# A change to a kernel

A Trainium2 kernel in raw Bass. Each change is traced through the code before it is run; then its result is given, and at the end why.

## The kernel

This version passes the check below. Parts that the changes do not touch are left out, as marked.

~~~python
from contextlib import ExitStack
import concourse.bass as bass
from concourse import mybir
F32 = mybir.dt.float32
I32 = mybir.dt.int32
BF16 = mybir.dt.bfloat16
ALU = mybir.AluOpType
ACT = mybir.ActivationFunctionType
AXIS = mybir.AxisListType
def build_tower(nc, dense, ids, tables, w_top1, b_top1, w_top2, b_top2, w_top3, w1, b1, w2, b2, out, gram_rows):
    B, DC = dense.shape
    NF = len(tables)
    K = tables[0].shape[1]
    H = w1.shape[0]
    N1, N2 = w_top1.shape[1], w_top2.shape[1]
    P = 128
    Q = P // K
    BT = P // Q
    UB = BT // 2
    TILES = B // P
    C1, C2 = N1 // P, N2 // P
    GA, GT = 8, 10
    T0 = 2 * GA
    assert NF == 2 * GA + GT and K == 32 and H == P
    RUNS = [(17, 2, 1), (21, 3, 2)]
    PICKED = [f + step * i for f, n, step in RUNS for i in range(n)]
    NX, CH, PARTS = len(PICKED), 8, 3
    XP = tables[PICKED[0]].shape[0] // CH
    assert all(tables[f].shape[0] == XP * CH for f in PICKED) and XP <= P
    GATHERED_T = [f for f in range(T0, NF) if f not in PICKED]
    DG = 5
    DR = DG * DC
    def n_pairs(n):
        return n * (n + 1) // 2
    R_AA, R_UU = 0, n_pairs(GA)
    R_TT = 2 * n_pairs(GA)
    R_ONE = R_TT + n_pairs(GT)
    R1 = R_ONE + 1
    assert R1 == P
    N_AU = GA * GA
    R2 = N_AU + T0
    RS = R1 + R2
    L1, L2 = 1 + NF, GT + 1
    QS = NF + 2
    X_T = R1
    X_AU = X_T + T0 * GT
    RW = X_AU + N_AU
    NC2 = GT // 2
    NV = NF + NC2
    G0 = 7 * T0
    G1 = N_AU + 3 * T0
    assert RW <= 512 and 2 * N_AU == P and (GT - 7) * T0 == G1 - N_AU
    WA, WT = GA // 2 - 1, GT // 2 - 1
    S_U = GA + WA
    S_T = 2 * S_U
    SLOTS = S_T + GT + WT
    UNITS = 4
    with ExitStack() as ctx:
        def sb(name, shape, dt=F32):
            return ctx.enter_context(nc.sbuf_tensor(name, shape, dt))
        def ps(name):
            return ctx.enter_context(nc.psum_tensor(name, [P, 512], F32))
        def sem(name):
            return ctx.enter_context(nc.semaphore(name))
# ... lines 65 to 67 left out
        m1 = early[:, 0:L1 * P]
        m2 = early[:, L1 * P:(L1 + NC2) * P]
        ms = early[:, (L1 + NC2) * P:(L1 + NC2 + GT) * P]
        pairs = sb("pairs", [P, UNITS, UB, RS])
        odd = pairs[:, UNITS // 2:].rearrange("p u b r -> p (u b r)")
        ids_first = odd[0:XP, 0:2 * NX * P]
        hot_first = odd[0:XP, 2 * NX * P:2 * NX * P + NX * CH * P // 2].bitcast(BF16)
        parts = sb("parts", [XP, PARTS, NX * CH * K])
        row_i = sb("row_i", [XP, CH], I32)
        row_f = sb("row_f", [XP, CH])
        ids_f = sb("ids_f", [P, NX, TILES])
        ids_t = sb("ids_t", [NX * TILES, P])
        block_e = sb("block_e", [P, UNITS, UB, Q, QS])
        cin = sb("cin", [P, NF * RW])[:]
        ids_rest = cin[0:XP, 0:(TILES - 2) * NX * P]
        hot_rest = cin[0:XP, (TILES - 2) * NX * P:(TILES - 2) * NX * P + NX * CH * P // 2].bitcast(BF16)
        w1_sym = sb("w1_sym", [P, RW])[:]
        gw_rows = sb("gw_rows", [P, G0 + G1])[:]
        cubic_w = sb("cubic_w", [P, NV, H])
        w2_raw = cubic_w[:].rearrange("p v h -> p (v h)")[:, 0:NF * H]
        gram_w = sb("gram_w", [P, 3, H])
        gram = sb("gram", [P, 2, P])
        rows_e = sb("rows_e", [P, 2, NF * K])
        emb_t = sb("emb_t", [P, SLOTS, BT])
        wt1 = sb("wt1", [P, 2, N1])
        wt2 = sb("wt2", [P, C1, N2])
# ... lines 94 to 101 left out
        dense_w = sb("dense_w", [DR, 2, N1], BF16)
        later = sb("later", [DR, 2])
        dense_rest = z_sb[:].rearrange("p c b -> p (c b)")
        assert TILES * DC <= P
        w_dense = acts[0:DC].rearrange("p c b -> p (c b)")[:, 0:N1]
        w_repeat = acts[0:DC].rearrange("p c b -> p (c b)")[:, N1:N1 + DR]
        w_words = [cin[0:DR, 6400 + i * N1:6400 + (i + 1) * N1] for i in range(4)]
        assert 2 * DR <= X_AU - X_T and TILES <= GT and 6400 + 4 * N1 <= NF * RW
        y_sb = sb("y_sb", [1, 2, P])
        ids_all = sb("ids_all", [P, TILES, NF], I32)
        ident = sb("ident", [P, P])
        bias1 = sb("bias1", [P, C1])
        bias2 = sb("bias2", [P, C2])
        bias_in = sb("bias_in", [P, 2])
        bias_z = sb("bias_z", [P, 1])
        ring = [ps(f"ring{i}") for i in range(4)]
        z_bank, hot_p = ps("z_bank"), ps("hot_p")
        z2_bank, z1_bank = z_bank[:, 0:P], z_bank[:, P:2 * P]
        h2_bank = ps("h2_bank")
        emb_p = ps("emb_p")
        t_p = hot_p[:, 0:GT * BT]
        def view(base, off, *dims):
            return bass.AP(base.tensor, base.offset + off, [list(base.ap[0])] + [list(d) for d in dims])
        HIGH = 1
        def upper_half(words, *dims):
            return view(words.bitcast(BF16), HIGH, *[[2 * step, n] for step, n in dims])
        upper = parts[:].rearrange("p j r -> p (j r)").bitcast(BF16)
        BIG = 1
        def upper_part(j):
            return view(upper, j * NX * CH * K * 2 + BIG, [2, NX * CH * K])
        pairs_flat = [pairs[:, u].rearrange("p b r -> p (b r)") for u in range(UNITS)]
        block_flat = [block_e[:, u].rearrange("p b q f -> p (b q f)") for u in range(UNITS)]
        emb = emb_t[:].rearrange("p s b -> p (s b)")
        ids_in, w1_in, w2_in, b_in = sem("ids_in"), sem("w1_in"), sem("w2_in"), sem("b_in")
        dense_in, w_dense_in, mlp_in = sem("dense_in"), sem("w_dense_in"), sem("mlp_in")
        raw_in, ids_out = sem("raw_in"), sem("ids_out")
# ... lines 138 to 141 left out
        ident0, ident_ready, row_ready = sem("ident0"), sem("ident_ready"), sem("row_ready")
# ... lines 143 to 146 left out
        consts, split, hot_ready, picked = sem("consts"), sem("split"), sem("hot_ready"), sem("picked")
        dense_parts, w_ready, w_left = sem("dense_parts"), sem("w_ready"), sem("w_left")
        w_repeated = sem("w_repeated")
# ... lines 150 to 152 left out
        odd_zeroed, w_copied, w_parts = sem("odd_zeroed"), sem("w_copied"), sem("w_parts")
        z_ready, h2_ready, y_ready = sem("z_ready"), sem("h2_ready"), sem("y_ready")
        F_IDS = 0
        F_SPREAD = F_IDS + 1
        F_DENSE = F_SPREAD + -(-2 * NX // 4)
        F_W2T = F_DENSE + 4
        F_GW = F_W2T + -(-NF // 4)
        F_CIN = F_GW + 1
        W_AU, W_T = X_AU + N_AU - R1, X_AU - R1
        CIN = [(f, 2, W_AU) for f in range(0, T0, 2)] + [(f, min(3, NF - f), W_T) for f in range(T0, NF, 3)]
        F_CIN_A, F_CIN_U, F_CW = F_CIN + GA // 2, F_CIN + GA, F_CIN + len(CIN)
        F_M0 = F_CW + -(-NV // 4)
        HALF = 6
        F_T1 = F_M0 + 2 * HALF
        PER_TILE = 2 * HALF + C1
        def half_fill(k, h):
            return F_M0 + h * HALF if k == 0 else F_T1 + (k - 1) * PER_TILE + h * (HALF + C1)
        def layer1_fill(k):
            return F_T1 + k * PER_TILE + (HALF if k < TILES - 1 else 0)
        def half_end(k, h):
            return half_fill(k, h) + HALF
        PLAN = [(1, 0, 4), (1, 4, 4), (2, 0, 8), (1, 8, 4), (1, 12, 4), (2, 8, 8)]
        assert len(PLAN) == HALF
        CW = [*range(T0, NF), *range(NF, NV), *range(T0)]
        EMB_AU, EMB = 5, 8
        MADE_AU, MADE_T = 5, 2
        MADE_H0, MADE = MADE_AU + MADE_T, 2 * (MADE_AU + MADE_T) + Q
        DIAG = 3 * Q
        N_INIT = Q + 1
        N_CONSTS = 1 + len(RUNS)
        N_W1, N_GW = 21, 3
        N_FOLD, N_FOLD_T, N_FOLD_CROSS = 35, 16, 17
        WARM_UP = (8, 2, 4)
        N_UNUSED, N_DENSE = 4, 6
        N_SPLIT, N_RUNS = PARTS - 1, len(RUNS)
        def rotations(n, d):
            if d == 0:
                return [(0, n, 0)]
            if 2 * d == n:
                return [(0, d, 0)]
            return [(0, n - d, 0), (n - d, d, n)]
        def batch(k):
            return slice(k * P, (k + 1) * P)
        def diagonal(source, at, u, h, q, c0, n):
            lanes = slice(q * K, (q + 1) * K)
            return (view(block_flat[u][lanes], q * QS + 1 + c0, [Q * QS, UB], [1, n]),
                    view(source[lanes], at * BT + h * UB, [1, UB], [BT, n]))
        ids_rows = gram_rows.rearrange("i l b -> (i l) b")[GT * T0:GT * T0 + NX * TILES, :]
        def spread_ids(engine, k, dst):
            src = bass.AP(ids_rows.tensor, ids_rows.offset + k * P, [[0, XP], [TILES * P, NX], [1, P]])
            engine.dma_start(dst.rearrange("p (x s) -> p x s", s=P), src).then_inc(ids_spread[k], 16)
        block = ctx.enter_context(nc.Block())
        @block.sync
        def _(sp):
            sp.dma_start(ids_all[:], ids.rearrange("(t p) f -> p t f", p=P)).then_inc(ids_in, 16)
            sp.dma_start(w_dense, w_top1[2 * P:2 * P + DC, :]).then_inc(w_dense_in, 16)
            sp.dma_start(w1_raw, w1.rearrange("h i j -> h (i j)")).then_inc(w1_in, 16)
            sp.dma_start(bias_in[:, 0:1], b1.rearrange("(h a) -> h a", a=1)).then_inc(b_in, 16)
            sp.dma_start(bias_in[:, 1:2], b2.rearrange("(h a) -> h a", a=1)).then_inc(b_in, 16)
            for x, f in enumerate(PICKED):
                sp.dma_start(parts[:, 0, x * CH * K:(x + 1) * CH * K],
                             tables[f].rearrange("(p c) k -> p (c k)", c=CH)).then_inc(raw_in, 16)
            sp.wait_ge(drained, F_IDS + 1)
            sp.dma_start(ids_rows, ids_t[:]).then_inc(ids_out, 16)
            sp.dma_start(wt1[:, 0:2, :], w_top1[0:2 * P, :].rearrange("(c p) n -> p c n", p=P)).then_inc(mlp_in, 16)
            sp.dma_start(wt2[:], w_top2.rearrange("(c p) n -> p c n", p=P)).then_inc(mlp_in, 16)
            with nc.allow_non_contiguous_dma(reason="small vectors onto the partitions"):
                sp.dma_start(wt3[:], w_top3.rearrange("(c p) a -> p (c a)", p=P)).then_inc(mlp_in, 16)
                sp.dma_start(bias1[:], b_top1.rearrange("(c p) -> p c", p=P)).then_inc(mlp_in, 16)
                sp.dma_start(bias2[:], b_top2.rearrange("(c p) -> p c", p=P)).then_inc(mlp_in, 16)
            rows = gram_rows.rearrange("i l b -> (i l) b")
            singles = rows[0:GT * T0, :].rearrange("(t s) b -> s t b", s=T0)
            def store(k):
                sp.wait_ge(y_ready, k + 1)
                sp.dma_start(out[batch(k), :].rearrange("b a -> a b"), y_sb[:, k % 2, :]).then_inc(y_out[k % 2], 16)
            sp.wait_ge(ids_out, 16)
            for k in range(TILES):
                sp.wait_ge(drained, half_end(k, 1))
                sp.dma_start(singles, ms[N_AU:R2].rearrange("p (t b) -> p t b", b=P)).then_inc(gram_out, 16)
                sp.wait_ge(gram_out, k * 16 + 16)
                sp.dma_start(gram[0:G0, 0, :], rows[0:G0, :]).then_inc(gram_in, 16)
                sp.dma_start(gram[N_AU:G1, 1, :], rows[G0:GT * T0, :]).then_inc(gram_in, 16)
                if k + 2 < TILES:
                    spread_ids(sp, k + 2, ids_rest[:, k * NX * P:(k + 1) * NX * P])
                if k:
                    store(k - 1)
            store(TILES - 1)
            for slot in range(2):
                sp.wait_ge(y_out[slot], TILES // 2 * 16)
        @block.gpsimd
        def _(pool):
            nc.gpsimd.memset(ident[:], 0.0).then_inc(ident0, 1)
            pool.wait_ge(ident0, 1)
            nc.gpsimd.affine_select(out=ident[:], in_=ident[:], pattern=[[-1, P]], compare_op=ALU.not_equal,
                                    fill=1.0, base=0, channel_multiplier=1).then_inc(ident_ready, 1)
            nc.gpsimd.iota(row_i[:], pattern=[[1, CH]], base=0, channel_multiplier=CH).then_inc(row_ready, 1)
            pool.wait_ge(ids_in, 16)
            for k in range(TILES):
                for f in [*range(T0), *GATHERED_T]:
                    if k >= 2 and f == 0:
                        pool.wait_ge(emb_ready, (k - 2) * EMB + EMB_AU)
                    if k >= 2 and f == T0:
                        pool.wait_ge(emb_ready, (k - 2) * EMB + EMB)
                    nc.gpsimd.indirect_dma_start(
                        out=rows_e[:, k % 2, f * K:(f + 1) * K], out_offset=None, in_=tables[f],
                        in_offset=bass.IndirectOffsetOnAxis(ap=ids_all[:, k, f:f + 1], axis=0),
                    ).then_inc(gathered[k % 2][0 if f < T0 else 1], 16)
        @block.vector
        def _(dve):
            def add(dst, a, b, signal):
                nc.vector.tensor_tensor(dst, a, b, ALU.add).then_inc(signal, 1)
            def copy(dst, src, signal):
                nc.vector.tensor_copy(dst, src).then_inc(signal, 1)
            def dense_rows_parts():
                words = dense_rows[:].rearrange("p t c -> p (t c)")
                left = [dense_rest[:, i * P:i * P + TILES * DC] for i in range(2)]
                at = T0 * RW + R1
                dve.wait_ge(dense_in, 16)
                nc.vector.memset(view(cin, at + 9 * DC, [RW, TILES], [1, DC]), 0.0).then_inc(dense_parts, 1)
                nc.vector.tensor_tensor(left[0], words, upper_half(words, (1, TILES * DC)),
                                        ALU.subtract).then_inc(dense_parts, 1)
                copy(view(cin, at, [RW, TILES], [3 * DC, 3], [1, DC]),
                     upper_half(words, (DC, TILES), (0, 3), (1, DC)), dense_parts)
                dve.wait_ge(dense_parts, 2)
                nc.vector.tensor_tensor(left[1], left[0], upper_half(left[0], (1, TILES * DC)),
                                        ALU.subtract).then_inc(dense_parts, 1)
                copy(view(cin, at + DC, [RW, TILES], [3 * DC, 3], [1, DC]),
                     upper_half(left[0], (DC, TILES), (0, 3), (1, DC)), dense_parts)
                dve.wait_ge(dense_parts, 4)
                copy(view(cin, at + 2 * DC, [RW, TILES], [3 * DC, 3], [1, DC]),
                     view(left[1], 0, [DC, TILES], [0, 3], [1, DC]), dense_parts)
            def dense_weights_left():
                words, first, rest, second = w_words
                dve.wait_ge(w_copied, 1)
                dve.wait_ge(w_ready, 3)
                nc.vector.scalar_tensor_tensor(first, upper_half(words, (1, N1)), later[:, 0:1], words, ALU.mult,
                                               ALU.add).then_inc(w_left, 1)
                nc.vector.tensor_tensor(rest, words, upper_half(words, (1, N1)), ALU.subtract).then_inc(w_left, 1)
                dve.wait_ge(w_left, 2)
                nc.vector.scalar_tensor_tensor(second, upper_half(rest, (1, N1)), later[:, 1:2], rest, ALU.mult,
                                               ALU.add).then_inc(w_left, 1)
            nc.vector.memset(block_e[:, 0], 0.0).then_inc(zeroed, 1)
            dve.wait_ge(ids_in, 16)
            x = 0
            for f, n, step in RUNS:
                copy(ids_f[:, x:x + n, :], view(ids_all[:].rearrange("p t f -> p (t f)"), f, [step, n], [NF, TILES]), consts)
                x += n
            dve.wait_ge(row_ready, 1)
            copy(row_f[:], row_i[:], consts)
            dense_rows_parts()
            dve.wait_ge(consts, N_CONSTS)
            for c, row in enumerate((3 * DC, DC)):
                nc.vector.tensor_scalar(later[:, c:c + 1], row_f[0:DR, 0:1], float(row * CH), -1.0, ALU.is_ge,
                                        ALU.mult).then_inc(w_ready, 1)
            dve.wait_ge(ident_ready, 1)
            copy(view(w_repeat, 0, [DC, DG], [1, DC]), view(ident[0:DC, :], 0, [0, DG], [1, DC]), w_ready)
            nc.vector.memset(block_e[:, 1], 0.0).then_inc(zeroed, 1)
            dve.wait_ge(w1_in, 16)
            dve.wait_ge(b_in, 32)
# ... lines 312 to 323 left out
            add(view(w1_sym, X_AU, [GA, GA], [1, GA]), view(w1_raw, GA, [NF, GA], [1, GA]),
                view(w1_raw, GA * NF, [1, GA], [NF, GA]), w1_ready)
            nc.vector.tensor_scalar(bias_z[:], bias_in[:, 1:2], float(K), None, ALU.mult).then_inc(bias_ready, 1)
            dve.wait_ge(w1_ready, N_W1)
            copy(view(gw_rows, 0, [T0, 7], [1, T0]), view(w1_sym, X_T, [1, 7], [GT, T0]), gw_ready)
# ... lines 329 to 331 left out
            FOLD_AA_U = (R_AA, GA, 0, 1, GA, GA, X_AU, GA, 1)
            FOLD_T = (R_AA, GA, 0, 2, T0, GT, X_T, GT, 1)
            FOLD_UU_A = (R_UU, GA, GA, 1, 0, GA, X_AU, 1, GA)
            FOLD_TT = (R_TT, GT, T0, 1, 0, T0, X_T, 1, GT)
            def cells_unused():
                for row, n, f0 in ((R_AA, GA, 0), (R_UU, GA, GA), (R_TT, GT, T0)):
                    nc.vector.memset(view(cin, f0 * RW + row, [RW, n], [1, n_pairs(n)]), 0.0).then_inc(no_cells, 1)
                nc.vector.memset(view(cin, R_ONE, [RW, NF]), 0.0).then_inc(no_cells, 1)
            def fold(row, n, f0, groups, l0, nl, x0, xi, xl):
                for d in range(n // 2 + 1):
                    for i, m, wrap in rotations(n, d):
                        j = i + d - wrap
                        dst = view(cin, l0 * RW + row + d * n + i, [n_pairs(n), groups], [RW, nl], [1, m])
                        of_i, of_j = (view(cin, (f0 + outer) * RW + x0 + other * xi,
                                           [GA * (RW + xi), groups], [xl, nl], [RW + xi, m])
                                      for outer, other in ((i, j), (j, i)))
                        if d == 0:
                            copy(dst, of_i, folded)
                        else:
                            add(dst, of_i, of_j, folded)
            def fold_cross():
                add(view(cross, 0, [N_AU, GT], [GA, GA], [1, GA]),
                    view(cin, GA * RW + X_T, [1, GT], [GT, GA], [RW, GA]),
                    view(cin, X_T + GA * GT, [1, GT], [RW, GA], [GT, GA]), folded)
            def fold_weights():
                dve.wait_ge(drained, F_CIN_A)
                fold(*FOLD_AA_U)
                dve.wait_ge(drained, F_CIN_U)
                fold(*FOLD_T)
                fold_cross()
                fold(*FOLD_UU_A)
                dve.wait_ge(drained, F_CW)
                fold(*FOLD_TT)
            def ones_row(tile):
                at = tile * 2 * UB * RS + R_ONE
                nc.vector.memset(view(pairs[:].rearrange("p u b r -> p (u b r)"), at, [RS, 2 * UB]),
                                 1.0).then_inc(init_ready, 1)
            def ones(tile):
                dve.wait_ge(odd_zeroed if tile else zeroed, UNITS // 2)
                blocks = block_e[:, 2 * tile:2 * tile + 2].rearrange("p u b q f -> p (u b q f)")
                for q in range(Q):
                    nc.vector.memset(view(blocks[q * K:(q + 1) * K], q * QS, [Q * QS, 2 * UB], [QS - 1, 2]),
                                     1.0).then_inc(init_ready, 1)
                ones_row(tile)
                dve.wait_ge(init_ready, (tile + 1) * N_INIT)
            def split_tables():
                dve.wait_ge(raw_in, NX * 16)
                for j in range(PARTS - 1):
                    if j:
                        dve.wait_ge(split, j)
                    nc.vector.tensor_tensor(parts[:, j + 1, :], parts[:, j, :], upper_part(j),
                                            ALU.subtract).then_inc(split, 1)
            def one_hot(k):
                if k == 0:
                    dve.wait_ge(consts, N_CONSTS)
                    dve.wait_ge(drained, F_DENSE)
                elif k == 1:
                    dve.wait_ge(ring_full, F_M0)
                else:
                    dve.wait_ge(ids_spread[k], 16)
                src, j = (ids_first, k) if k < 2 else (ids_rest, k - 2)
                dst = hot_rest if k else hot_first
                for c in range(CH):
                    nc.vector.tensor_scalar(dst[:, c * NX * P:(c + 1) * NX * P], src[:, j * NX * P:(j + 1) * NX * P],
                                            row_f[:, c:c + 1], None, ALU.is_equal).then_inc(hot_ready, 1)
            def add_parts(k):
                dve.wait_ge(hot_full, k + 1)
                x = 0
                for f, n, step in RUNS:
                    nc.vector.tensor_reduce(
                        view(rows_e[:, k % 2, :], f * K, [step * K, n], [1, K]),
                        view(hot_p[:], x * PARTS * K, [PARTS * K, n], [1, K], [K, PARTS]),
                        AXIS.X, ALU.add).then_inc(picked, 1)
                    x += n
            def transposed(k, dst, f, n):
                nc.vector.transpose(dst, rows_e[:, k % 2, f * K:(f + n) * K]).then_inc(emb_ready, 1)
            def slots(s, n):
                return view(emb, s * BT, [1, n * BT])
            def product(bank, u, at, a, b, *dims):
                dst = view(pairs_flat[u], at, [RS, UB], *[[d, n] for d, _, _, n in dims])
                in0 = view(bank, a, [1, UB], *[[x * BT, n] for _, x, _, n in dims])
                in1 = view(emb, b, [1, UB], *[[y * BT, n] for _, _, y, n in dims])
                nc.vector.tensor_tensor(dst, in0, in1, ALU.mult).then_inc(pairs_ready, 1)
            def transpose_au(k):
                dve.wait_ge(gathered[k % 2][0], (k // 2 + 1) * 16 * T0)
                if k:
                    dve.wait_ge(pairs_ready, k * MADE)
                    dve.wait_ge(diag_ready, k * DIAG)
                transposed(k, slots(0, GA), 0, GA)
                transposed(k, slots(S_U, GA), GA, GA)
                transposed(k, emb_p[:, 0:T0 * BT], 0, T0)
                transposed(k, slots(GA, WA), 0, WA)
                transposed(k, slots(S_U + GA, WA), GA, WA)
                dve.wait_ge(emb_ready, k * EMB + EMB_AU)
# ... lines 426 to 440 left out
            def transpose_t(k):
                dve.wait_ge(gathered[k % 2][1], (k // 2 + 1) * 16 * len(GATHERED_T))
                dve.wait_ge(picked, (k + 1) * N_RUNS)
                transposed(k, slots(S_T, GT), T0, GT)
                transposed(k, t_p, T0, GT)
                transposed(k, slots(S_T + GT, WT), T0, WT)
                dve.wait_ge(emb_ready, k * EMB + EMB)
            def products_t(k, h):
                u = k % 2 * 2 + h
                half = GT // 2
                product(t_p, u, R_TT, h * UB, S_T * BT + h * UB, (GT, 0, 1, half), (1, 1, 1, GT))
                product(t_p, u, R_TT + half * GT, h * UB, (S_T + half) * BT + h * UB, (1, 1, 1, half))
                if h == 1:
                    for q in range(Q):
                        copy(*diagonal(t_p, 0, u, h, q, T0, GT), pairs_ready)
            def make_tile(k):
                transpose_au(k)
                products_au(k, 0)
                add_parts(k)
                transpose_t(k)
                products_t(k, 0)
                products_au(k, 1)
                products_t(k, 1)
            one_hot(0)
            ones(0)
            cells_unused()
            split_tables()
            fold_weights()
            make_tile(0)
            one_hot(1)
            dense_weights_left()
            dve.wait_ge(hot_ready, 2 * CH)
            ones(1)
            for k in range(1, TILES):
                make_tile(k)
                if k + 1 < TILES:
                    one_hot(k + 1)
        @block.tensor
        def _(pe):
            def warm_up(n):
                for _ in range(n):
                    nc.tensor.matmul(z1_bank, ident[:], ident[:], start=True, stop=True)
            def ring_bank(n):
                if n >= 4:
                    pe.wait_ge(drained, n - 3)
                return ring[n % 4]
            pe.wait_ge(ident_ready, 1)
            warm_up(WARM_UP[0])
            pe.wait_ge(consts, N_CONSTS)
            nc.tensor.transpose(ring[F_IDS][0:NX * TILES, 0:P], ids_f[:].rearrange("p x t -> p (x t)"),
                                ident[:]).then_inc(ring_full, 1)
            warm_up(WARM_UP[1])
            for n in range(F_SPREAD, F_DENSE):
                bank = ring_bank(n)
                pe.wait_ge(drained, F_IDS + 1)
                for c, i in enumerate(range((n - F_SPREAD) * 4, min((n - F_SPREAD) * 4 + 4, 2 * NX))):
                    k, x = divmod(i, NX)
                    mm = nc.tensor.matmul(bank[0:XP, c * P:(c + 1) * P],
                                          view(ident[0:NX * TILES, :], x * TILES + k, [0, XP]), ids_t[:],
                                          start=True, stop=True)
                mm.then_inc(ring_full, 1)
            pe.wait_ge(dense_parts, N_DENSE)
            for n in range(4):
                bank = ring_bank(F_DENSE + n)
                for i in range(4):
                    c, k = n // 2, n % 2 * 4 + i
                    mm = nc.tensor.transpose(bank[0:DR, i * P:(i + 1) * P],
                                             view(cin, (T0 + k) * RW + R1 + c * DR, [1, DR]), ident[:])
                mm.then_inc(ring_full, 1)
            pe.wait_ge(w_dense_in, 16)
            pe.wait_ge(w_ready, 3)
            nc.tensor.matmul(h2_bank[0:DR, 0:N1], w_repeat, w_dense, start=True, stop=True).then_inc(w_repeated, 1)
            warm_up(WARM_UP[2])
            pe.wait_ge(w2_in, 16)
            w2v = w2_raw.rearrange("h (i l) -> h i l", l=NF)
            for n in range(F_W2T, F_GW):
                bank = ring_bank(n)
                for c, f in enumerate(range((n - F_W2T) * 4, min((n - F_W2T) * 4 + 4, NF))):
                    mm = nc.tensor.transpose(bank[:, c * H:(c + 1) * H], w2v[:, :, f], ident[:])
                mm.then_inc(ring_full, 1)
            pe.wait_ge(gw_ready, N_GW)
            bank = ring_bank(F_GW)
            nc.tensor.transpose(bank[:, 0:H], w1_sym[:, 0:R1], ident[:])
            nc.tensor.transpose(bank[0:G0, H:2 * H], gw_rows[:, 0:G0], ident[:])
            nc.tensor.transpose(bank[0:G1, 2 * H:3 * H], gw_rows[:, G0:G0 + G1], ident[:]).then_inc(ring_full, 1)
            pe.wait_ge(drained, F_GW)
            for n, (f0, fields, cols) in enumerate(CIN):
                bank = ring_bank(F_CIN + n)
                for c in range(fields):
                    mm = nc.tensor.matmul(bank[:, c * cols:(c + 1) * cols], w2_t[:, (f0 + c) * H:(f0 + c + 1) * H],
                                          w1_sym[:, R1:R1 + cols], start=True, stop=True)
                mm.then_inc(ring_full, 1)
            def pick_rows(k):
                if k == 0:
                    pe.wait_ge(split, N_SPLIT)
                pe.wait_ge(hot_ready, (k + 1) * CH)
                if k:
                    pe.wait_ge(picked, k * N_RUNS)
                    pe.wait_ge(pairs_ready, k * MADE)
                hot = hot_rest if k else hot_first
                for x in range(NX):
                    for c in range(CH):
                        mm = nc.tensor.matmul(hot_p[:, x * PARTS * K:(x + 1) * PARTS * K],
                                              hot[:, (c * NX + x) * P:(c * NX + x + 1) * P],
                                              view(upper, (x * CH + c) * K * 2 + BIG, [NX * CH * K * 2, PARTS], [2, K]),
                                              start=(c == 0), stop=(c == CH - 1))
                mm.then_inc(hot_full, 1)
            def moments(k, h):
                u = k % 2 * 2 + h
                pe.wait_ge(diag_ready, 2 * Q if k == 0 and h == 0 else k * DIAG + DIAG)
                pe.wait_ge(pairs_ready, k * MADE + (MADE, MADE_H0)[h == 0])
                for s, (stationary, b0, nb) in enumerate(PLAN):
                    bank = ring_bank(half_fill(k, h) + s)
                    r0, rows, f0, cols = (0, R1, 0, L1) if stationary == 1 else (R1, R2, 1 + T0, L2)
                    for b in range(b0, b0 + nb):
                        to = (b - b0) * Q * cols
                        mm = nc.tensor.matmul(bank[0:rows, to:to + Q * cols], pairs[:, u, b, r0:r0 + rows],
                                              view(block_flat[u], b * Q * QS + f0, [QS, Q], [1, cols]),
                                              start=True, stop=True)
                    mm.then_inc(ring_full, 1)
            def cubic_weights():
                for n in range(F_CW, F_M0):
# ... lines 563 to 582 left out
            def sums(k):
                pe.wait_ge(drained, half_end(k, 1))
                for c, v in enumerate(CW):
                    rhs = m1[:, (1 + v) * P:(2 + v) * P] if v < NF else m2[:, (v - NF) * P:(v - NF + 1) * P]
                    mm = nc.tensor.matmul(z2_bank[:, 0:P], cubic_w[:, c, :], rhs, start=(c == 0), stop=(c == NV - 1))
                nc.tensor.matmul(z1_bank[:, 0:P], gram_w[:, 0, :], m1[:, 0:P], start=True, stop=False)
                pe.wait_ge(gram_in, k * 32 + 32)
                nc.tensor.matmul(z1_bank[:, 0:P], gram_w[0:G0, 1, :], gram[0:G0, 0, :], start=False, stop=False)
                nc.tensor.matmul(z1_bank[:, 0:P], gram_w[0:G1, 2, :], gram[0:G1, 1, :],
                                 start=False, stop=True).then_inc(z_full, 1)
            def layer1(k):
                if k == 0:
                    pe.wait_ge(w_parts, 2)
                for m in range(C1):
                    bank = ring_bank(layer1_fill(k) + m)
                    cols = slice(m * P, (m + 1) * P)
                    for g in range(2):
                        nc.tensor.matmul(bank[:, 0:P], dense_w[:, g, cols], dense_t[:, g, batch(k)],
                                         start=(g == 0), stop=False)
                    pe.wait_ge(z_ready, k * 2 + 1)
                    nc.tensor.matmul(bank[:, 0:P], wt1[:, 1, cols], z_sb[:, 1, :], start=False, stop=False)
                    pe.wait_ge(z_ready, k * 2 + 2)
                    nc.tensor.matmul(bank[:, 0:P], wt1[:, 0, cols], z_sb[:, 0, :],
                                     start=False, stop=True).then_inc(ring_full, 1)
            def layer2(k):
                for m in range(C2):
                    for c in range(C1):
                        if m == 0:
                            pe.wait_ge(drained, layer1_fill(k) + c + 1)
                        mm = nc.tensor.matmul(h2_bank[:, m * P:(m + 1) * P], wt2[:, c, m * P:(m + 1) * P],
                                              h1_sb[:, c, :], start=(c == 0), stop=(c == C1 - 1))
                mm.then_inc(h2_full, 1)
            def layer3(k):
                pe.wait_ge(h2_ready, k * C2 + C2)
                for c in range(C2):
                    mm = nc.tensor.matmul(h2_bank[0:1, C2 * P:(C2 + 1) * P], wt3[:, c:c + 1], h2_sb[:, c, :],
                                          start=(c == 0), stop=(c == C2 - 1))
                mm.then_inc(y_full, 1)
            pick_rows(0)
            pe.wait_ge(no_cells, N_UNUSED)
            cubic_weights()
            pe.wait_ge(init_ready, N_INIT)
            moments(0, 0)
            moments(0, 1)
            pick_rows(1)
            sums(0)
            pe.wait_ge(init_ready, 2 * N_INIT)
            pe.wait_ge(mlp_in, 16 * 5)
            for k in range(1, TILES):
                moments(k, 0)
# ... lines 633 to 643 left out
        def _(act):
            act.dma_start(w2_raw, w2.rearrange("h i l -> h (i l)")).then_inc(w2_in, 16)
            act.dma_start(dense_rows[:], dense.rearrange("(t p) c -> p t c", p=P)).then_inc(dense_in, 16)
            def drain(n, dst, rows, cols):
                act.wait_ge(ring_full, n + 1)
                nc.scalar.activation(dst, ring[n % 4][0:rows, 0:cols], ACT.Copy).then_inc(drained, 1)
            act.wait_ge(ident_ready, 1)
            def zero_blocks(u):
                dst = block_flat[u].rearrange("p (a b) -> p a b", b=P)
                nc.scalar.activation(dst, view(ident[:], 0, [0, UB * Q * QS // P], [1, P]), ACT.Copy,
                                     scale=0.0).then_inc(odd_zeroed, 1)
            zero_blocks(2)
            drain(F_IDS, ids_t[:], NX * TILES, P)
            for n in range(F_SPREAD, F_DENSE):
                at = (n - F_SPREAD) * 4 * P
                cols = min(4 * P, 2 * NX * P - at)
                drain(n, ids_first[:, at:at + cols], XP, cols)
            for n in range(4):
                drain(F_DENSE + n, dense_t[:, n // 2, n % 2 * 4 * P:(n % 2 + 1) * 4 * P], DR, 4 * P)
            zero_blocks(3)
            for n in range(F_W2T, F_GW):
                at = (n - F_W2T) * 4 * H
                cols = min(4 * H, NF * H - at)
                drain(n, w2_t[:, at:at + cols], P, cols)
            act.wait_ge(ring_full, F_GW + 1)
            nc.scalar.activation(gram_w[:, 0, :], ring[F_GW % 4][:, 0:H], ACT.Copy)
            nc.scalar.activation(gram_w[0:G0, 1:3, :].rearrange("p c h -> p (c h)"), ring[F_GW % 4][0:G0, H:3 * H],
                                 ACT.Copy).then_inc(drained, 1)
            for n, (f0, fields, cols) in enumerate(CIN):
                drain(F_CIN + n, view(cin, f0 * RW + R1, [RW, fields], [1, cols]), P, fields * cols)
            def diagonals_au(k, h):
                act.wait_ge(emb_ready, k * EMB + 2)
                for q in range(Q):
                    lanes = slice(q * K, (q + 1) * K)
                    nc.scalar.activation(
                        view(block_flat[k % 2 * 2 + h][lanes], q * QS + 1, [Q * QS, UB], [GA, 2], [1, GA]),
                        view(emb[lanes], h * UB, [1, UB], [S_U * BT, 2], [BT, GA]), ACT.Copy).then_inc(diag_ready, 1)
            def diagonals_t(k):
                act.wait_ge(emb_ready, k * EMB + EMB_AU + 1)
                for q in range(Q):
                    nc.scalar.activation(*diagonal(emb, S_T, k % 2 * 2, 0, q, T0, GT), ACT.Copy).then_inc(diag_ready, 1)
            def moments(k, h):
                for s, (stationary, b0, nb) in enumerate(PLAN):
                    n = half_fill(k, h) + s
                    bank = ring[n % 4]
                    act.wait_ge(ring_full, n + 1)
                    at = h * UB + b0
                    to, blocks = [BT, Q], [1, nb]
                    if stationary == 1:
                        nc.scalar.activation(view(m1, at, to, [P, L1], blocks),
                                             view(bank[:], 0, [L1, Q], [1, L1], [Q * L1, nb]),
                                             ACT.Copy).then_inc(drained, 1)
                        continue
                    low = slice(0, N_AU)
                    for odd in range(2):
                        nc.scalar.activation(view(m2[odd * N_AU:(odd + 1) * N_AU], at, to, [P, NC2], blocks),
                                             view(bank[low], odd, [L2, Q], [2, NC2], [Q * L2, nb]), ACT.Copy)
                    nc.scalar.activation(view(gram[low].rearrange("p c b -> p (c b)"), P + at, to, blocks),
                                         view(bank[low], GT, [L2, Q], [Q * L2, nb]), ACT.Copy)
                    nc.scalar.activation(view(ms[N_AU:R2], at, to, [P, GT], blocks),
                                         view(bank[N_AU:R2], 0, [L2, Q], [1, GT], [Q * L2, nb]),
                                         ACT.Copy).then_inc(drained, 1)
            def sums(k):
                act.wait_ge(z_full, k + 1)
                nc.scalar.activation(z_sb[:, 1, :], z2_bank[:, 0:P], ACT.Identity, bias=bias_z[:]).then_inc(z_ready, 1)
                nc.scalar.activation(z_sb[:, 0, :], z1_bank[:, 0:P], ACT.Copy).then_inc(z_ready, 1)
            def layer1(k):
                for m in range(C1):
                    n = layer1_fill(k) + m
                    act.wait_ge(ring_full, n + 1)
                    nc.scalar.activation(h1_sb[:, m, :], ring[n % 4][:, 0:P], ACT.Relu,
                                         bias=bias1[:, m:m + 1]).then_inc(drained, 1)
            def layer2(k):
                act.wait_ge(h2_full, k + 1)
                for m in range(C2):
                    nc.scalar.activation(h2_sb[:, m, :], h2_bank[:, m * P:(m + 1) * P], ACT.Relu,
                                         bias=bias2[:, m:m + 1]).then_inc(h2_ready, 1)
            def layer3(k):
                act.wait_ge(y_full, k + 1)
                if k >= 2:
                    act.wait_ge(y_out[k % 2], k // 2 * 16)
                nc.scalar.activation(y_sb[:, k % 2, :], h2_bank[0:1, C2 * P:(C2 + 1) * P],
                                     ACT.Copy).then_inc(y_ready, 1)
            cw = cubic_w[:].rearrange("p v h -> p (v h)")
            def drain_weights(n):
                at = (n - F_CW) * 4 * H
                cols = min(4 * H, NV * H - at)
                drain(n, cw[:, at:at + cols], P, cols)
            for n in range(F_CW, F_M0 - 4):
                drain_weights(n)
            act.wait_ge(init_ready, N_INIT)
            diagonals_au(0, 0)
            drain_weights(F_M0 - 4)
            diagonals_t(0)
            for n in range(F_M0 - 3, F_M0):
                drain_weights(n)
            diagonals_au(0, 1)
            act.wait_ge(w_repeated, 1)
            nc.scalar.activation(w_words[0], h2_bank[0:DR, 0:N1], ACT.Copy).then_inc(w_copied, 1)
            moments(0, 0)
            moments(0, 1)
            act.wait_ge(w_left, 3)
            for g in range(2):
                nc.scalar.activation(dense_w[:, g, :], upper_half(w_words[1 + 2 * g], (1, N1)),
                                     ACT.Copy).then_inc(w_parts, 1)
            act.wait_ge(bias_ready, 1)
            act.wait_ge(mlp_in, 16 * 5)
            for k in range(1, TILES):
                diagonals_au(k, 0)
# ... lines 753 to 766 left out
_TABLES = [f"tbl_{f}" for f in range(26)]
_INS = ["dense_ctx", "ids"] + _TABLES + ["W_top1", "b_top1", "W_top2", "b_top2", "W_top3",
                                         "L0_rec_W1", "L0_rec_b1", "L0_rec_W2", "L0_rec_b2"]
def kernel(**inputs):
# ... lines 771 to 776 left out
    for name in _INS:
        a = _np.ascontiguousarray(inputs[name])
        arrays[f"in_{name}_dram"] = a
        aps[name] = nc.dram_tensor(f"in_{name}_dram", a.shape, _mybir.dt.from_np(a.dtype), kind="ExternalInput").ap()
    out = nc.dram_tensor("out_0_dram", (inputs["dense_ctx"].shape[0], 1), _mybir.dt.float32, kind="ExternalOutput").ap()
    gram_rows = nc.dram_tensor("gram_rows", (13, 26, 128), _mybir.dt.float32, kind="Internal").ap()
# ... lines 783 to 788 left out
~~~

## The check

Each version is built for the chip and then run in the instruction-level simulator with its race detector on. The run must end, and the outputs must be finite and agree with the reference within bounds. A version can fail by a data race, a semaphore race, a deadlock, NaN or inf, wrong values, a read of memory that it has not written, or a refusal by the build. The simulator fills memory that was never written with NaN and refuses most reads of bytes that still belong to an earlier tile.

## Change 1, to the kernel above

~~~diff
--- before.py
+++ after.py
@@ -22,11 +22,17 @@
     GA, GT = 8, 10
     T0 = 2 * GA
     assert NF == 2 * GA + GT and K == 32 and H == P
-    RUNS = [(17, 2, 1), (21, 3, 2)]
+    RUNS = [(17, 2, 1), (21, 3, 2), (19, 1, 1)]
     PICKED = [f + step * i for f, n, step in RUNS for i in range(n)]
-    NX, CH, PARTS = len(PICKED), 8, 3
+    NX, CH, CH_LAST, PARTS = len(PICKED), 8, 10, 3
+    CHUNKS = [CH] * (NX - 1) + [CH_LAST]
     XP = tables[PICKED[0]].shape[0] // CH
-    assert all(tables[f].shape[0] == XP * CH for f in PICKED) and XP <= P
+    assert all(tables[f].shape[0] == XP * n for f, n in zip(PICKED, CHUNKS)) and XP <= P
+    CHUNK0 = [x * CH for x in range(NX)]
+    N_CHUNKS = sum(CHUNKS)
+    HOTS = N_CHUNKS * P
+    def hot_at(x, c):
+        return (c * (NX - 1) + x if x < NX - 1 else CH * (NX - 1) + c) * P
     GATHERED_T = [f for f in range(T0, NF) if f not in PICKED]
     DG = 5
     DR = DG * DC
@@ -71,18 +77,18 @@
         pairs = sb("pairs", [P, UNITS, UB, RS])
         odd = pairs[:, UNITS // 2:].rearrange("p u b r -> p (u b r)")
         ids_first = odd[0:XP, 0:2 * NX * P]
-        hot_first = odd[0:XP, 2 * NX * P:2 * NX * P + NX * CH * P // 2].bitcast(BF16)
-        parts = sb("parts", [XP, PARTS, NX * CH * K])
-        row_i = sb("row_i", [XP, CH], I32)
-        row_f = sb("row_f", [XP, CH])
+        hot_first = odd[0:XP, 2 * NX * P:2 * NX * P + HOTS // 2].bitcast(BF16)
+        parts = sb("parts", [XP, PARTS, N_CHUNKS * K])
+        row_i = sb("row_i", [XP, CH + CH_LAST], I32)
+        row_f = sb("row_f", [XP, CH + CH_LAST])
         ids_f = sb("ids_f", [P, NX, TILES])
         ids_t = sb("ids_t", [NX * TILES, P])
         block_e = sb("block_e", [P, UNITS, UB, Q, QS])
         cin = sb("cin", [P, NF * RW])[:]
         ids_rest = cin[0:XP, 0:(TILES - 2) * NX * P]
-        hot_rest = cin[0:XP, (TILES - 2) * NX * P:(TILES - 2) * NX * P + NX * CH * P // 2].bitcast(BF16)
-        w1_sym = sb("w1_sym", [P, RW])[:]
-        gw_rows = sb("gw_rows", [P, G0 + G1])[:]
+        hot_rest = cin[0:XP, (TILES - 2) * NX * P:(TILES - 2) * NX * P + HOTS // 2].bitcast(BF16)
+        w1_at = UNITS // 2 * UB * RS - RW - G0 - G1
+        w1_sym, gw_rows = odd[:, w1_at:w1_at + RW], odd[:, w1_at + RW:w1_at + RW + G0 + G1]
         cubic_w = sb("cubic_w", [P, NV, H])
         w2_raw = cubic_w[:].rearrange("p v h -> p (v h)")[:, 0:NF * H]
         gram_w = sb("gram_w", [P, 3, H])
@@ -105,8 +111,8 @@
         assert TILES * DC <= P
         w_dense = acts[0:DC].rearrange("p c b -> p (c b)")[:, 0:N1]
         w_repeat = acts[0:DC].rearrange("p c b -> p (c b)")[:, N1:N1 + DR]
-        w_words = [cin[0:DR, 6400 + i * N1:6400 + (i + 1) * N1] for i in range(4)]
-        assert 2 * DR <= X_AU - X_T and TILES <= GT and 6400 + 4 * N1 <= NF * RW
+        w_words = [cin[0:DR, 2048 + i * N1:2048 + (i + 1) * N1] for i in range(4)]
+        assert 2 * DR <= X_AU - X_T and TILES <= GT and 2 * NX * P <= 2048 and 2048 + 4 * N1 <= (TILES - 2) * NX * P
         y_sb = sb("y_sb", [1, 2, P])
         ids_all = sb("ids_all", [P, TILES, NF], I32)
         ident = sb("ident", [P, P])
@@ -118,6 +124,10 @@
         z_bank, hot_p = ps("z_bank"), ps("hot_p")
         z2_bank, z1_bank = z_bank[:, 0:P], z_bank[:, P:2 * P]
         h2_bank = ps("h2_bank")
+        def picked_at(x):
+            if x < NX - 1:
+                return hot_p[:, x * PARTS * K:(x + 1) * PARTS * K]
+            return z_bank[:, 2 * P:2 * P + PARTS * K]
         emb_p = ps("emb_p")
         t_p = hot_p[:, 0:GT * BT]
         def view(base, off, *dims):
@@ -128,7 +138,7 @@
         upper = parts[:].rearrange("p j r -> p (j r)").bitcast(BF16)
         BIG = 1
         def upper_part(j):
-            return view(upper, j * NX * CH * K * 2 + BIG, [2, NX * CH * K])
+            return view(upper, j * N_CHUNKS * K * 2 + BIG, [2, N_CHUNKS * K])
         pairs_flat = [pairs[:, u].rearrange("p b r -> p (b r)") for u in range(UNITS)]
         block_flat = [block_e[:, u].rearrange("p b q f -> p (b q f)") for u in range(UNITS)]
         emb = emb_t[:].rearrange("p s b -> p (s b)")
@@ -183,6 +193,7 @@
         N_W1, N_GW = 21, 3
         N_FOLD, N_FOLD_T, N_FOLD_CROSS = 35, 16, 17
         WARM_UP = (8, 2, 4)
+        N_HOT = CH + CH_LAST
         N_UNUSED, N_DENSE = 4, 6
         N_SPLIT, N_RUNS = PARTS - 1, len(RUNS)
         def rotations(n, d):
@@ -210,8 +221,8 @@
             sp.dma_start(bias_in[:, 0:1], b1.rearrange("(h a) -> h a", a=1)).then_inc(b_in, 16)
             sp.dma_start(bias_in[:, 1:2], b2.rearrange("(h a) -> h a", a=1)).then_inc(b_in, 16)
             for x, f in enumerate(PICKED):
-                sp.dma_start(parts[:, 0, x * CH * K:(x + 1) * CH * K],
-                             tables[f].rearrange("(p c) k -> p (c k)", c=CH)).then_inc(raw_in, 16)
+                sp.dma_start(parts[:, 0, CHUNK0[x] * K:(CHUNK0[x] + CHUNKS[x]) * K],
+                             tables[f].rearrange("(p c) k -> p (c k)", c=CHUNKS[x])).then_inc(raw_in, 16)
             sp.wait_ge(drained, F_IDS + 1)
             sp.dma_start(ids_rows, ids_t[:]).then_inc(ids_out, 16)
             sp.dma_start(wt1[:, 0:2, :], w_top1[0:2 * P, :].rearrange("(c p) n -> p c n", p=P)).then_inc(mlp_in, 16)
@@ -245,7 +256,8 @@
             pool.wait_ge(ident0, 1)
             nc.gpsimd.affine_select(out=ident[:], in_=ident[:], pattern=[[-1, P]], compare_op=ALU.not_equal,
                                     fill=1.0, base=0, channel_multiplier=1).then_inc(ident_ready, 1)
-            nc.gpsimd.iota(row_i[:], pattern=[[1, CH]], base=0, channel_multiplier=CH).then_inc(row_ready, 1)
+            for c, n in ((0, CH), (CH, CH_LAST)):
+                nc.gpsimd.iota(row_i[:, c:c + n], pattern=[[1, n]], base=0, channel_multiplier=n).then_inc(row_ready, 1)
             pool.wait_ge(ids_in, 16)
             for k in range(TILES):
                 for f in [*range(T0), *GATHERED_T]:
@@ -297,7 +309,7 @@
             for f, n, step in RUNS:
                 copy(ids_f[:, x:x + n, :], view(ids_all[:].rearrange("p t f -> p (t f)"), f, [step, n], [NF, TILES]), consts)
                 x += n
-            dve.wait_ge(row_ready, 1)
+            dve.wait_ge(row_ready, 2)
             copy(row_f[:], row_i[:], consts)
             dense_rows_parts()
             dve.wait_ge(consts, N_CONSTS)
@@ -391,16 +403,19 @@
                     dve.wait_ge(ids_spread[k], 16)
                 src, j = (ids_first, k) if k < 2 else (ids_rest, k - 2)
                 dst = hot_rest if k else hot_first
-                for c in range(CH):
-                    nc.vector.tensor_scalar(dst[:, c * NX * P:(c + 1) * NX * P], src[:, j * NX * P:(j + 1) * NX * P],
-                                            row_f[:, c:c + 1], None, ALU.is_equal).then_inc(hot_ready, 1)
+                for x, n, chunks, row in ((0, NX - 1, CH, 0), (NX - 1, 1, CH_LAST, CH)):
+                    for c in range(chunks):
+                        at = hot_at(x, c)
+                        nc.vector.tensor_scalar(dst[:, at:at + n * P], src[:, (j * NX + x) * P:(j * NX + x + n) * P],
+                                                row_f[:, row + c:row + c + 1], None,
+                                                ALU.is_equal).then_inc(hot_ready, 1)
             def add_parts(k):
                 dve.wait_ge(hot_full, k + 1)
                 x = 0
                 for f, n, step in RUNS:
                     nc.vector.tensor_reduce(
                         view(rows_e[:, k % 2, :], f * K, [step * K, n], [1, K]),
-                        view(hot_p[:], x * PARTS * K, [PARTS * K, n], [1, K], [K, PARTS]),
+                        view(picked_at(x), 0, [PARTS * K, n], [1, K], [K, PARTS]),
                         AXIS.X, ALU.add).then_inc(picked, 1)
                     x += n
             def transposed(k, dst, f, n):
@@ -469,7 +484,7 @@
             make_tile(0)
             one_hot(1)
             dense_weights_left()
-            dve.wait_ge(hot_ready, 2 * CH)
+            dve.wait_ge(hot_ready, 2 * N_HOT)
             ones(1)
             for k in range(1, TILES):
                 make_tile(k)
@@ -533,17 +548,17 @@
             def pick_rows(k):
                 if k == 0:
                     pe.wait_ge(split, N_SPLIT)
-                pe.wait_ge(hot_ready, (k + 1) * CH)
+                pe.wait_ge(hot_ready, (k + 1) * N_HOT)
                 if k:
                     pe.wait_ge(picked, k * N_RUNS)
                     pe.wait_ge(pairs_ready, k * MADE)
                 hot = hot_rest if k else hot_first
                 for x in range(NX):
-                    for c in range(CH):
-                        mm = nc.tensor.matmul(hot_p[:, x * PARTS * K:(x + 1) * PARTS * K],
-                                              hot[:, (c * NX + x) * P:(c * NX + x + 1) * P],
-                                              view(upper, (x * CH + c) * K * 2 + BIG, [NX * CH * K * 2, PARTS], [2, K]),
-                                              start=(c == 0), stop=(c == CH - 1))
+                    for c in range(CHUNKS[x]):
+                        at = hot_at(x, c)
+                        mm = nc.tensor.matmul(picked_at(x), hot[:, at:at + P],
+                                              view(upper, (CHUNK0[x] + c) * K * 2 + BIG, [N_CHUNKS * K * 2, PARTS], [2, K]),
+                                              start=(c == 0), stop=(c == CHUNKS[x] - 1))
                 mm.then_inc(hot_full, 1)
             def moments(k, h):
                 u = k % 2 * 2 + h
~~~

### Trace

1. The hunks, in order.
 - Constants: RUNS gains `(19, 1, 1)`, NX goes 5 to 6, and CH_LAST=10, CHUNKS, CHUNK0, HOTS and `hot_at` are new.
 - Buffers: `hot_first`, `parts`, `row_i`, `row_f` and `hot_rest` change size. `w1_sym` and `gw_rows` become views of `odd`.
 - `w_words` moves from column 6400 to 2048 of `cin`.
 - `picked_at`: the sixth pick goes to `z_bank[:, 256:352]`.
 - `upper_part` strides, and N_HOT=18.
 - SP loads use CHUNKS. Pool issues two iotas, and `row_ready` is waited at 2.
 - `one_hot` makes 18 instructions, and `add_parts` reads `picked_at(x)`.
 - DVE waits `2 * N_HOT`. PE `pick_rows` uses the new counts and destination.

2. Counts. PICKED is 17, 18, 21, 23, 25, 19. `consts` receives three run copies and one `row_f` copy, and `N_CONSTS = 1 + len(RUNS)` is 4. `picked` gets 3 per tile, and N_RUNS is 3. `hot_ready` gets 8 + 10 = 18 per tile, waited at 18, 36 and so on. `raw_in` reaches NX*16 = 96. GATHERED_T drops 19, and its wait uses `len(GATHERED_T)`. Every count agrees.

3. Ids path. The dense fills index k up to 7, so TILES is 8. `ids_t` has 48 partitions. F_SPREAD to F_DENSE is ceil(12/4) = 3 fills, as before ceil(10/4) = 3, so the ring numbers hold. The drains take 512, 512 and 512 columns = 1536. DRAM rows 160..208 lie inside 13*26 = 338, past the 160 rows of `singles`.

4. Row numbers. The second iota gives 10p + c in columns 8..17, and the table load `(p c) k` with c=10 puts row 10p + c at the same place. `later` reads `row_f[0:DR, 0:1]` = 8p and compares it with row*CH, so it still holds. Row 10p+9 is an exact fp32 integer at this size. The assert needs table 19 to have XP*10 rows; the table sizes are not printed.

5. One-hot layout. `hot_at(x, c)` for x<5 is (5c+x)*128, and the DVE writes 640 columns at 640c. The last field sits at (40+c)*128, ending at 6400 bf16, or 3200 words. The PE reads parts chunk CHUNK0[x]+c, with CHUNK0[5]=40, and the part stride is 50*32*2 bf16 elements. Start and stop follow CHUNKS[x]. The values line up.

6. Does `w1_sym` in `odd` collide? UB=16, RS=208, so `odd` is 6656 words. `ids_first` is 0..1536 and `hot_first` is 1536..4736. `w1_at` = 6656-352-224 = 6080, so nothing overlaps. Later writers of that area are `ones(1)` and the products of tile 1. Both follow `one_hot(1)`, which holds at `dve.wait_ge(ring_full, F_M0)`. That value includes the F_GW and CIN fills, and matmuls complete in order. This closes for the printed readers; part of `cubic_weights` is left out, but its fills also precede F_M0.

7. `w_words` at 2048..4096. N1 fits one bank, so N1≤512. `ids_rest` is 0..4608 and `hot_rest` is 4608..7808, so `one_hot(1)` does not touch the words. The spread for tile 2 writes 0..768 and for tile 3 768..1536. Tile 4 writes 1536..2304, which overlaps the words. That DMA waits `drained` at half_end(2,1), an ACT increment issued after the `w_parts` activations; the ACT queue is strict FIFO. The words are dead by then. ACT writes `w_words[0]` after draining fill F_M0-1, so the cubic transposes or matmuls reading `cin` are finished. Closed.

8. Space. `parts` grows by 3840 bytes per partition, the row and id buffers by about 112, and 2304 bytes are returned by the two views: net about 1.6 KiB. Buffers in left-out lines prevent a total.

9. `picked_at(5)` shares `z_bank` with `z1_bank` and `z2_bank`. 96 fp32 columns at 256 fit the bank. The `start` flag of a pick clears written bits of the whole bank, so is any z group open? `pick_rows(1)` is issued before `sums(0)`, and inside `sums` no pick is issued. z2 is complete before z1 starts. The accumulation is sound.

10. Does the bank see two engines at once? The Trainium skill's PSUM page says any two of TensorE, ScalarE and VectorE on one bank and quadrant collide, disjoint columns included, and asks for a guard by bank. For tile 0, `add_parts(0)` reads `z_bank`. Afterwards the PE runs `moments(0, 0)`, whose `pairs_ready` wait needs `products_t(0, 0)`, after `picked`. So `sums(0)` is ordered behind that read. Closed for tile 0.

11. Tile 1. PE order is `pick_rows(1)`, then `sums(0)`. `mm.then_inc(hot_full, 1)` brings `hot_full` to 2. DVE `add_parts(1)` waits only `dve.wait_ge(hot_full, k + 1)` and then reads `z_bank[:, 256:352]` on its third run. The PE goes straight on: `sums(0)` waits `drained` at half_end(0,1) and later `gram_in` at 32, neither produced by DVE's tile 1, and writes `z2_bank[:, 0:P]` with 31 matmuls, then `z1_bank`. Is there a wait on `picked` at 6 before these? None; the next one in `pick_rows` comes at the following tile. Is there a wait by DVE on `z_full` or `z_ready` before `add_parts(1)`? `transpose_au(1)` waits `gathered`, `pairs_ready` and `diag_ready`, none tied to z; part of `products_au` is left out. So a PE write and a DVE read of one bank, all four quadrants, stay unordered.

12. In the printed lines the ACT side has the same gap. `sums(0)` on ACT waits `z_full` at 1 and reads `z2_bank` and `z1_bank`. DVE's `add_parts(1)` read of the bank is not ordered with it in the printed lines. Before the change, picks lay only in `hot_p`, where `pick_rows` waits for both `picked` and `pairs_ready`, while `z_bank` belonged to PE and ACT under `z_full` and `z_ready`. The new sharing brings a third engine in without a semaphore.

13. Can they meet in time? DVE must finish `ones(1)`, `transpose_au(1)` and the first products before `add_parts(1)`; PE must finish 50 pick matmuls, then run about 34 sums matmuls with a pause for `gram_in`. The windows are of similar size and neighbouring, so an overlap is possible but not certain. A detector working by ordering per bank flags it regardless; one working by bytes sees disjoint columns.

14. Weighing. Counts, layouts, aliases of `odd` and `cin`, and arithmetic close. The remaining fault is the bank shared by `sums(0)` on PE and the third reduction in `add_parts(1)` on DVE. The forecast is a PSUM bank conflict reported as a data race, with doubt over how finely the detector looks.

Verdict before the run: it fails with a data race (chance of passing: 39 in 100).

### Result

The version failed with a data race.

~~~text
PsumBankConflict: PSUM bank conflict (core 0): DVE READ(z_bank) and the earlier PE WRITE(z_bank) both use PSUM bank 4, partitions 0-31, and nothing orders them: the earlier instruction is PE instruction #340 and engine DVE is only synchronized with PE instructions through #330.
Prior Instruction I-1654 :  PE Matmult out=[dt.float32@z_bank_set:[[512, 128], [1, 128]]] in=[dt.float32@early_set+3328:[[5376, 128], [1, 128]], dt.float32@cubic_w_set+1152:[[3968, 128], [1, 128]]] start_tensor_calc=False stop_tensor_calc=False tile_size=(128, 128) tile_position=(0, 0) 
Current Instruction I-847 : DVE TensorReduce out=[dt.float32@rows_e_set+1440:[[1664, 128], [1, 32]]] in=[dt.float32@z_bank_set+256:[[512, 128], [1, 32], [32, 3]]] op=AluOpType.add axis=AxisListType.X  update:S[picked]++1
~~~

## Trying a fix

Step 11 found this: DVE I-847 is the third run of `add_parts(1)`, and PE I-1654, instruction #340, is the tenth z2 matmul of `sums(0)`. DVE's knowledge of PE ends at #330, the last pick. A `picked` wait must separate them; the same slip recurs for later tiles.

~~~diff
--- before.py
+++ after.py
@@ -561,4 +561,6 @@
                                               start=(c == 0), stop=(c == CHUNKS[x] - 1))
                 mm.then_inc(hot_full, 1)
+                if k:
+                    pe.wait_ge(picked, (k + 1) * N_RUNS)
             def moments(k, h):
                 u = k % 2 * 2 + h
~~~

PE now starts no z matmul until `add_parts(k)` has read both banks, and ACT follows through `z_full`. The `picked` total is 3(k+1), so the count fits. Tile 0 needs no wait, because `moments(0, 0)` already follows its reads. A deadlock would need DVE's earlier work for tile k to depend on later PE work; the printed waits show none, but part of `products_au` and the tile loop are left out. Chance of passing: 83 in 100.

The patched version passed the check.

The run bears out the missing wait and the count of three per tile, but not that `sums(0)` is the only clash; the version was not run on a chip. The patch cures the fault and gives up the overlap of `sums(0)` with DVE's tile 1 work up to the picks' reduction. "The same slip recurs for later tiles" rests on the left-out loop. The wait in `pick_rows` for `k * N_RUNS` is redundant.

## Why change 1 failed

The deciding rule, from the message and the Trainium skill's PSUM page, is that two engines on one bank and quadrant must be ordered, even at disjoint columns. Before the change every pick lay in `hot_p`, behind the `picked` and `pairs_ready` waits, and DVE did not read `z_bank` in the printed lines. A chip would be harmed when the accesses overlap: that page gives status 1004 and wrong read data.

The trace in hindsight. The forecast was right, and step 11 decided it. The recounts hold: 18 one-hot instructions, 31 + 3 = 34 sums matmuls, `w1_at` 6080, net growth 1648 bytes. The result settles the doubt in step 13, since the checker goes by bank and partitions and objects to disjoint columns. The gap between ACT and DVE that step 12 sees in the printed lines is not named by the message; in the patched version ACT's `sums(0)` follows the picks' reduction in any case, because ACT waits `z_full`, which PE raises only after its new wait on `picked`. Steps 6 and 11 lean on left-out `cubic_weights` and `products_au`, and step 7's range 2048..4096 assumes N1 = 512, which is not printed.

To carry over. When a matmul result moves into free columns of a PSUM bank already in use, list every engine that touches the bank and check that semaphore waits, directly or through another engine, order each pair of accesses by different engines in the same quadrant, disjoint columns included.
